# First version of a five-pass graph-attention and layer-norm kernel in raw Bass, with hand-placed semaphores and per-engine loops

A Trainium2 kernel in raw Bass, reviewed for correctness before it was run.

## The reference

~~~python
import numpy as np
import jax
import jax.numpy as jnp
def _softmax(x, axis=-1):
    return jax.nn.softmax(x, axis=axis)
def _gelu(x):
    return jax.nn.gelu(x, approximate=True)
def _silu(x):
    return jax.nn.silu(x)
def _sigmoid(x):
    return jax.nn.sigmoid(x)
def _layernorm(x, axis=-1, eps=1e-05):
    m = jnp.mean(x, axis=axis, keepdims=True)
    v = jnp.var(x, axis=axis, keepdims=True)
    return (x - m) / jnp.sqrt(v + eps)
def _scatter_add(tgt, idx, src, axis=0):
    return tgt.at[idx].add(src)
def _segment_sum(src, seg, n):
    return jax.ops.segment_sum(src, seg, n)
kernel_name = 'mk_adj_resnorm_d4_adj_r2_5a3117'
def setup_inputs(seed: int=0):
    np.random.seed(seed)
    _w = jnp.asarray
    def _rec_inputs():
        import jax
        import jax.numpy as jnp
        _gk = jax.random.key(seed)
        x = -0.001547 + 1.001 * jax.random.normal(jax.random.fold_in(_gk, 1), (8192, 64), jnp.float32)
        _a = jax.random.bernoulli(jax.random.fold_in(_gk, 2), 0.000244141, (8192, 8192))
        _a = jnp.logical_or(_a, jnp.swapaxes(_a, -1, -2))
        _a = jnp.logical_or(_a, jnp.eye(8192, dtype=bool))
        adj = _a.astype(jnp.int32)
        return (x, adj)
    x, adj = _rec_inputs()
    def _L0_gnn_setup():
        import jax, jax.numpy as jnp
        import numpy as np
        N = 2048
        C = 64
        GDEP = 2
        HID = 32
        ALPHA = 0.2
        NEG_INF = jnp.float32(-9000000000000000.0)
        def _gat_layer(h, adj_mask, W_l, lw, lb, a):
            Wh = h @ W_l
            L1, L2 = (lw[:C], lw[C:])
            u = Wh @ L1 @ a
            v = Wh @ L2 @ a
            c = lb @ a
            e = jax.nn.leaky_relu(u + v.T + c, negative_slope=ALPHA)
            scores = jnp.where(adj_mask, e, NEG_INF)
            att = jax.nn.softmax(scores, axis=1)
            return jax.nn.elu(att @ Wh)
        key = jax.random.key(seed)
        ks = jax.random.split(key, 8)
        x = jax.random.normal(ks[0], (N, C), jnp.float32)
        adj = jax.random.randint(ks[1], (N, N), 0, 2, jnp.int32)
        W = jax.random.normal(ks[2], (GDEP, C, C), jnp.float32) / np.sqrt(C)
        lin_w = jax.random.normal(ks[3], (GDEP, 2 * C, HID), jnp.float32) / np.sqrt(2 * C)
        lin_b = jnp.zeros((GDEP, HID), jnp.float32)
        attn = jax.random.normal(ks[4], (GDEP, HID, 1), jnp.float32) / np.sqrt(HID)
        mlp_w = jax.random.normal(ks[5], ((GDEP + 1) * C, C), jnp.float32) / np.sqrt((GDEP + 1) * C)
        mlp_b = jnp.zeros((C,), jnp.float32)
        return dict(x=x, adj=adj, W=W, lin_w=lin_w, lin_b=lin_b, attn=attn, mlp_w=mlp_w, mlp_b=mlp_b)
    _L0_gnn_all = _L0_gnn_setup()
    _L0_gnn_in = {k: v for k, v in _L0_gnn_all.items() if k in ('W', 'lin_w', 'lin_b', 'attn', 'mlp_w', 'mlp_b')}
    del _L0_gnn_all
    def _L1_gnn_setup():
        import jax, jax.numpy as jnp
        import numpy as np
        N = 10000
        F = 64
        O = 64
        key = jax.random.key(seed)
        k1, k2, k3 = jax.random.split(key, 3)
        x = jax.random.normal(k1, (N, F), dtype=jnp.float32)
        adj = jax.random.randint(k2, (N, N), 0, 2, dtype=jnp.int32)
        stdv = float(np.sqrt(6.0 / (2 * F + O)))
        weight = jax.random.uniform(k3, (2 * F, O), dtype=jnp.float32, minval=-stdv, maxval=stdv)
        bias = jnp.zeros((O,), dtype=jnp.float32)
        return {'x': x, 'adj': adj, 'weight': weight, 'bias': bias}
    _L1_gnn_all = _L1_gnn_setup()
    _L1_gnn_in = {k: v for k, v in _L1_gnn_all.items() if k in ('weight', 'bias')}
    del _L1_gnn_all
    def _L2_gnn_setup():
        import jax, jax.numpy as jnp
        import numpy as np
        N = 6144
        IN_C = 64
        OUT_C = 64
        NEG_INF = -1000000000.0
        key = jax.random.key(seed)
        k1, k2, k3, k4 = jax.random.split(key, 4)
        x = jax.random.normal(k1, (N, IN_C), dtype=jnp.float32)
        edge_index = jax.random.randint(k2, (N, N), 0, 2, dtype=jnp.int32)
        weight_w = jax.random.normal(k3, (IN_C, OUT_C), dtype=jnp.float32) * (1.0 / np.sqrt(IN_C))
        weight_a = jax.random.normal(k4, (2 * OUT_C, 1), dtype=jnp.float32) * (1.0 / np.sqrt(OUT_C))
        bias = jnp.zeros((OUT_C,), dtype=jnp.float32)
        return {'x': x, 'edge_index': edge_index, 'weight_w': weight_w, 'weight_a': weight_a, 'bias': bias}
    _L2_gnn_all = _L2_gnn_setup()
    _L2_gnn_in = {k: v for k, v in _L2_gnn_all.items() if k in ('weight_w', 'weight_a', 'bias')}
    del _L2_gnn_all
    def _L3_gnn_setup():
        import jax, jax.numpy as jnp
        import numpy as np
        ALPHA = 0.2
        NEG_INF = -9000000000000000.0
        key = jax.random.key(seed)
        k1, k2, k3, k4 = jax.random.split(key, 4)
        N, F_IN, F_OUT = (512, 64, 64)
        h = jax.random.normal(k1, (N, F_IN), dtype=jnp.float32)
        adj = jax.random.randint(k2, (N, N), 0, 2, dtype=jnp.int32)
        lim_W = 1.414 * np.sqrt(6.0 / (F_IN + F_OUT))
        W = jax.random.uniform(k3, (F_IN, F_OUT), minval=-lim_W, maxval=lim_W, dtype=jnp.float32)
        lim_a = 1.414 * np.sqrt(6.0 / (2 * F_OUT + 1))
        a = jax.random.uniform(k4, (2 * F_OUT, 1), minval=-lim_a, maxval=lim_a, dtype=jnp.float32)
        return {'h': h, 'adj': adj, 'W': W, 'a': a}
    _L3_gnn_all = _L3_gnn_setup()
    _L3_gnn_in = {k: v for k, v in _L3_gnn_all.items() if k in ('W', 'a')}
    del _L3_gnn_all
    return {'x': x, 'adj': adj, 'L0_gnn_W': _L0_gnn_in['W'], 'L0_gnn_lin_w': _L0_gnn_in['lin_w'], 'L0_gnn_lin_b': _L0_gnn_in['lin_b'], 'L0_gnn_attn': _L0_gnn_in['attn'], 'L0_gnn_mlp_w': _L0_gnn_in['mlp_w'], 'L0_gnn_mlp_b': _L0_gnn_in['mlp_b'], 'L1_gnn_weight': _L1_gnn_in['weight'], 'L1_gnn_bias': _L1_gnn_in['bias'], 'L2_gnn_weight_w': _L2_gnn_in['weight_w'], 'L2_gnn_weight_a': _L2_gnn_in['weight_a'], 'L2_gnn_bias': _L2_gnn_in['bias'], 'L3_gnn_W': _L3_gnn_in['W'], 'L3_gnn_a': _L3_gnn_in['a']}
def reference(x, adj, L0_gnn_W, L0_gnn_lin_w, L0_gnn_lin_b, L0_gnn_attn, L0_gnn_mlp_w, L0_gnn_mlp_b, L1_gnn_weight, L1_gnn_bias, L2_gnn_weight_w, L2_gnn_weight_a, L2_gnn_bias, L3_gnn_W, L3_gnn_a):
    import jax
    import jax.numpy as jnp
    def _L0_gnn_ref(x, adj, W, lin_w, lin_b, attn, mlp_w, mlp_b):
        import jax, jax.numpy as jnp
        import numpy as np
        N = 2048
        C = 64
        GDEP = 2
        HID = 32
        ALPHA = 0.2
        NEG_INF = jnp.float32(-9000000000000000.0)
        def _gat_layer(h, adj_mask, W_l, lw, lb, a):
            Wh = h @ W_l
            L1, L2 = (lw[:C], lw[C:])
            u = Wh @ L1 @ a
            v = Wh @ L2 @ a
            c = lb @ a
            e = jax.nn.leaky_relu(u + v.T + c, negative_slope=ALPHA)
            scores = jnp.where(adj_mask, e, NEG_INF)
            att = jax.nn.softmax(scores, axis=1)
            return jax.nn.elu(att @ Wh)
        mask = adj > 0
        h = x
        outs = [h]
        for i in range(GDEP):
            h = ALPHA * x + (1.0 - ALPHA) * _gat_layer(h, mask, W[i], lin_w[i], lin_b[i], attn[i])
            outs.append(h)
        ho = jnp.concatenate(outs, axis=-1)
        return ho @ mlp_w + mlp_b
    def _L1_gnn_ref(x, adj, weight, bias):
        import jax, jax.numpy as jnp
        import numpy as np
        N = 10000
        F = 64
        O = 64
        a = (adj == 1).astype(x.dtype)
        deg = jnp.sum(a, axis=1, keepdims=True)
        x1 = a @ x / deg
        n_x = jnp.concatenate([x1, x], axis=1)
        return n_x @ weight + bias
    def _L2_gnn_ref(x, edge_index, weight_w, weight_a, bias):
        import jax, jax.numpy as jnp
        import numpy as np
        N = 6144
        IN_C = 64
        OUT_C = 64
        NEG_INF = -1000000000.0
        wh = x @ weight_w
        a_src = weight_a[:OUT_C, 0]
        a_dst = weight_a[OUT_C:, 0]
        e = (wh @ a_src)[:, None] + (wh @ a_dst)[None, :]
        e = jax.nn.leaky_relu(e, negative_slope=0.01)
        scores = jnp.where(edge_index > 0, e, NEG_INF)
        attention = jax.nn.softmax(scores, axis=1)
        out = attention @ wh
        return out + bias
    def _L3_gnn_ref(h, adj, W, a):
        import jax, jax.numpy as jnp
        import numpy as np
        ALPHA = 0.2
        NEG_INF = -9000000000000000.0
        F_OUT = W.shape[1]
        Wh = h @ W
        a1, a2 = (a[:F_OUT, 0], a[F_OUT:, 0])
        e = (Wh @ a1)[:, None] + (Wh @ a2)[None, :]
        e = jax.nn.leaky_relu(e, negative_slope=ALPHA)
        scores = jnp.where(adj > 0, e, jnp.float32(NEG_INF))
        attention = jax.nn.softmax(scores, axis=1)
        h_prime = attention @ Wh
        return jax.nn.elu(h_prime)
    x = _layernorm(x + _L0_gnn_ref(x, adj, L0_gnn_W, L0_gnn_lin_w, L0_gnn_lin_b, L0_gnn_attn, L0_gnn_mlp_w, L0_gnn_mlp_b), axis=-1)
    x = _layernorm(x + _L1_gnn_ref(x, adj, L1_gnn_weight, L1_gnn_bias), axis=-1)
    x = _layernorm(x + _L2_gnn_ref(x, adj, L2_gnn_weight_w, L2_gnn_weight_a, L2_gnn_bias), axis=-1)
    x = _layernorm(x + _L3_gnn_ref(x, adj, L3_gnn_W, L3_gnn_a), axis=-1)
    return x
_drawn_inputs = setup_inputs
def setup_inputs(seed=0):
    import zlib
    import numpy as np
    out = dict(_drawn_inputs(seed))
    spreads = {'L0_gnn_lin_b': (0.0, 0.8),
     'L0_gnn_mlp_b': (0.0, 0.1),
     'L1_gnn_bias': (0.0, 0.1),
     'L2_gnn_bias': (0.0, 0.1)}
    factors = {}
    for name, (base, spread) in spreads.items():
        noise = np.random.default_rng([zlib.crc32(name.encode()), seed]).standard_normal(out[name].shape)
        drawn = base * np.exp(spread * noise) if base else spread * noise
        out[name] = jnp.asarray(drawn.astype(out[name].dtype))
    for name, factor in factors.items():
        out[name] = (out[name] * factor).astype(out[name].dtype)
    return out
~~~

## The kernel

A first version; none has passed the check yet.

The kernel keeps all 8192 nodes resident in SBUF. It runs four GAT passes and one mean-aggregation pass over a dense int32 adjacency, streamed in half-row tiles. Each pass projects the nodes through one packed weight block, and each GAT pass broadcasts the destination scores with a ones-times-diagonal matmul. Masked softmax rows are then built, transposed on the PE and multiplied by a table that carries a ones column for the denominator. Five engine programs overlap through double-buffered `s`, `pt`, `xt` and PSUM banks, with semaphore counts that run on across layers.

~~~python
from contextlib import ExitStack
import numpy as np
import concourse.bass as bass
from concourse import mybir
F32 = mybir.dt.float32
BF16 = mybir.dt.bfloat16
I32 = mybir.dt.int32
ALU = mybir.AluOpType
ACT = mybir.ActivationFunctionType
AX = mybir.AxisListType.X
P = 128
N = 8192
C = 64
NT = N // P
TC = C + 2
RC = TC + C
UT = 4
NU = NT // UT
GT = 8
NG = NT // GT
HALF = N // 2
TB = 4
NB = NT // TB
NEG = 9.0e15
EPS = 1e-5
HID = 32
L0_MIX = 0.2
SLOPE = [0.2, 0.2, None, 0.01, 0.2]
NL = len(SLOPE)
MLP2 = NL * RC
WT = MLP2 + C
A2 = WT + 4 * (C + 1)
LT = A2 + 4
AV = LT + 2 * 2 * C
LB = AV + 2
BLOB = LB + 2 * (C + 1)
WT_OF = {0: 0, 1: 1, 3: 2, 4: 3}
class Count:
    def __init__(self, sem):
        self.sem, self.base, self.turn, self.per, self.k = sem, 0, 0, 0, 0
    def loop(self, turn, per):
        self.base, self.turn, self.per, self.k = self.base + self.k, turn, per, 0
    def end(self, turns):
        assert self.k == self.per, (self.k, self.per)
        self.base, self.turn, self.per, self.k = self.base + turns * self.per, 0, 0, 0
    def at(self):
        return self.turn * self.per + (self.base + self.k) if self.per else self.base + self.k
def build(nc, x_in, adj_in, blob_in, out):
    adj_t = adj_in.rearrange("(t p) j -> t p j", p=P)
    with ExitStack() as ctx:
        def sb(name, shape, dt):
            return ctx.enter_context(nc.sbuf_tensor(name, shape, dt))
        def sem(name):
            return ctx.enter_context(nc.semaphore(name))
        x = sb("nodes", [P, NT, C], F32)
        res = sb("res", [P, NT, C], F32)
        hid = sb("hid", [P, NT, C], F32)
        tab = sb("tab", [P, NT, TC], F32)
        own = sb("own", [P, NT], F32)
        w = sb("w", [P, BLOB], F32)
        ident = sb("ident", [P, P], F32)
        ones = sb("ones", [P, P], F32)
        xt = sb("xt", [C + 1, 2, UT * P], F32)
        a2 = sb("a2", [C, 2, 2], F32)
        stat = sb("stat", [P, NT], F32)
        mean = sb("mean", [P, NT], F32)
        vb = sb("vb", [P, N], F32)
        adjb = sb("adjb", [P, 2, HALF], I32)
        s = sb("s", [P, 2, N], F32)
        pt = sb("pt", [P, 2, TB * P], F32)
        stage = pt[:, :, 0:UT * C].rearrange("p b (k c) -> p b k c", c=C)
        nmax = sb("nmax", [P, 2], F32)
        rden = sb("rden", [P, 2], F32)
        ps = ctx.enter_context(nc.psum_tensor("ps", [P, 8, 512], F32))
        big = s[:, :, :].rearrange("p a (t c) -> p (a t) c", c=C)
        sqs = big[:, 0:NT, :]
        x_loaded = sem("x_loaded")
        w_loaded = sem("w_loaded")
        const_made = sem("const_made")
        vec_const = sem("vec_const")
        w_mm = sem("w_mm")
        w_cp = sem("w_cp")
        staged = sem("staged")
        t_turned = sem("t_turned")
        xt_copied = sem("xt_copied")
        proj_done = sem("proj_done")
        proj_used = sem("proj_used")
        nodes_ready = sem("nodes_ready")
        diag_made = sem("diag_made")
        vb_summed = sem("vb_summed")
        vb_ready = sem("vb_ready")
        adj_loaded = [sem("adj_loaded0"), sem("adj_loaded1")]
        adj_used = sem("adj_used")
        z_ready = sem("z_ready")
        max_ready = sem("max_ready")
        p_ready = sem("p_ready")
        m_ready = sem("m_ready")
        p_turned = sem("p_turned")
        pt_copied = sem("pt_copied")
        pt_used = sem("pt_used")
        agg_used = sem("agg_used")
        vec_step = sem("vec_step")
        elu_in = sem("elu_in")
        elu_exp = sem("elu_exp")
        var_ready = sem("var_ready")
        std_ready = sem("std_ready")
        out_stored = sem("out_stored")
        block = ctx.enter_context(nc.Block())
        GATS = [l for l in range(NL) if SLOPE[l] is not None]
        STAGES = [0, 1, None, 2, 3, 4]
        def gats_before(l):
            return sum(k < l for k in GATS)
        def stages_before(l):
            return STAGES.index(l)
        @block.sync
        def _(sp):
            sp.dma_start(x[:, :, :], x_in.rearrange("(t p) c -> p t c", p=P)).then_inc(x_loaded, 16)
            sp.dma_start(w[0:C + 1, :], blob_in).then_inc(w_loaded, 16)
            for l in range(NL):
                def load(t):
                    for h in range(2):
                        if not (l == 0 and isinstance(t, int) and t == 0):
                            sp.wait_ge(adj_used, (t + (l * NT - 1)) * 2 + h + 1)
                        sp.dma_start(adjb[:, h, :], adj_t[bass.ds(t, 1), :, h * HALF:(h + 1) * HALF].rearrange(
                            "a p j -> p (a j)")).then_inc(adj_loaded[h], 16)
                load(0)
                with sp.Fori(1, NT) as t:
                    load(t)
            sp.wait_ge(nodes_ready, NL + 1)
            sp.dma_start(out.rearrange("(t p) c -> p t c", p=P), x[:, :, :]).then_inc(out_stored, 16)
            sp.wait_ge(out_stored, 16)
        @block.gpsimd
        def _(pool):
            pool.memset(ident[:, :], 0.0).then_inc(const_made, 1)
            pool.memset(ones[:, :], 1.0).then_inc(const_made, 1)
            pool.memset(tab[:, :, C + 1:C + 2], 1.0).then_inc(const_made, 1)
            pool.wait_ge(const_made, 3)
            pool.memset(xt[C:C + 1, :, :], 1.0).then_inc(const_made, 1)
            pool.wait_ge(const_made, 4)
            pool.affine_select(out=ident[:, :], in_=ident[:, :], compare_op=ALU.not_equal, fill=1.0,
                               base=0, pattern=[[-1, P]], channel_multiplier=1).then_inc(const_made, 1)
        @block.tensor
        def _(pe):
            pe.wait_ge(w_loaded, 16)
            pe.wait_ge(const_made, 5)
            for l in range(2):
                for k in range(2):
                    mm = pe.matmul(ps[0:C, 0, 2 * l + k:2 * l + k + 1], w[0:HID, LT + (2 * l + k) * C:LT + (2 * l + k + 1) * C],
                                   w[0:HID, AV + l:AV + l + 1], start=True, stop=True)
            mm.then_inc(w_mm, 1)
            pe.wait_ge(w_cp, 1)
            for l in GATS:
                o = ps[0:C + 1, 1 + WT_OF[l], 0:2]
                rhs = a2[:, l, :] if l < 2 else w[0:C, A2 + 2 * (l - 3):A2 + 2 * (l - 2)]
                lhs = w[0:C, WT + WT_OF[l] * (C + 1):WT + (WT_OF[l] + 1) * (C + 1)]
                mm = pe.matmul(o, lhs, rhs, start=True, stop=(l >= 2))
                if l < 2:
                    mm = pe.matmul(ps[0:C + 1, 1 + WT_OF[l], 1:2], w[0:HID, LB + l * (C + 1):LB + (l + 1) * (C + 1)],
                                   w[0:HID, AV + l:AV + l + 1], start=False, stop=True)
            mm.then_inc(w_mm, 1)
            pe.wait_ge(x_loaded, 16)
            pe.wait_ge(w_cp, 2)
            def turn(base, q, b, first):
                if not first:
                    pe.wait_ge(xt_copied, q + (base - 1))
                pe.wait_ge(staged, q + (base + 1))
                for k in range(UT):
                    mm = pe.matmul(ps[0:C, b, k * P:(k + 1) * P], stage[:, b, k, :], ident[:, :], start=True, stop=True)
                mm.then_inc(t_turned, 1)
            def product(n, base, q, b, first):
                pe.wait_ge(xt_copied, q + (base + 1))
                if not first:
                    pe.wait_ge(proj_used, q + (base - 1))
                l = STAGES[n]
                for k in range(UT):
                    o = ps[:, 2 + 2 * b + k // 2, :]
                    lhs = xt[:, b, k * P:(k + 1) * P]
                    if l is None:
                        mm = pe.matmul(o[:, (k % 2) * RC:(k % 2) * RC + C], lhs, w[0:C + 1, MLP2:MLP2 + C],
                                       start=True, stop=True)
                    else:
                        mm = pe.matmul(o[:, (k % 2) * RC:(k % 2 + 1) * RC], lhs, w[0:C + 1, l * RC:(l + 1) * RC],
                                       start=True, stop=True)
                mm.then_inc(proj_done, 1)
            def project(n):
                base = n * NU
                turn(base, 0, 0, n == 0)
                turn(base, 1, 1, n == 0)
                product(n, base, 0, 0, n == 0)
                product(n, base, 1, 1, n == 0)
                with pe.Fori(1, NU // 2) as i:
                    for b in range(2):
                        turn(base, 2 * i + b, b, False)
                    for b in range(2):
                        product(n, base, 2 * i + b, b, False)
            def spread(l):
                base = gats_before(l) * NU
                pe.wait_ge(proj_used, (stages_before(l) + 1) * NU)
                def unit(q, b, first):
                    pe.wait_ge(diag_made, q + (base + 1))
                    if not first:
                        pe.wait_ge(vb_ready, q + (base - 1))
                    pe.matmul(ps[:, b, :], ones[:, :], pt[:, b, :], start=True, stop=True).then_inc(vb_summed, 1)
                unit(0, 0, l == 0)
                unit(1, 1, l == 0)
                with pe.Fori(1, NU // 2) as i:
                    for b in range(2):
                        unit(2 * i + b, b, False)
                pe.wait_ge(vb_ready, base + NU)
            def aggregate(l):
                if SLOPE[l] is not None:
                    spread(l)
                else:
                    pe.wait_ge(proj_used, (stages_before(l) + 1) * NU)
                def tile(t, b, first):
                    if SLOPE[l] is None:
                        pe.wait_ge(m_ready, t + 1)
                    else:
                        pe.wait_ge(p_ready, t + (gats_before(l) * NT + 1))
                    tb = t * NB + l * NT * NB
                    def turned(g):
                        if not (first and g < 2):
                            pe.wait_ge(pt_copied, tb + (g - 1))
                        for k in range(TB):
                            j = g * TB + k
                            mm = pe.transpose(ps[:, g % 2, k * P:(k + 1) * P], s[:, b, j * P:(j + 1) * P], ident[:, :])
                        mm.then_inc(p_turned, 1)
                    def summed(g):
                        pe.wait_ge(pt_copied, tb + (g + 1))
                        for k in range(TB):
                            j = g * TB + k
                            mm = pe.matmul(ps[:, 2 + b, 0:TC], pt[:, g % 2, k * P:(k + 1) * P], tab[:, j, :],
                                           start=(j == 0), stop=(j == NT - 1))
                        mm.then_inc(pt_used, 1)
                    turned(0)
                    if not (l == 0 and isinstance(t, int) and t < 2):
                        pe.wait_ge(agg_used, t + (l * NT - 1))
                    for g in range(NB):
                        if g + 1 < NB:
                            turned(g + 1)
                        summed(g)
                tile(0, 0, l == 0)
                tile(1, 1, False)
                with pe.Fori(1, NT // 2) as i:
                    for b in range(2):
                        tile(2 * i + b, b, False)
            for n, l in enumerate(STAGES):
                project(n)
                if l is not None:
                    aggregate(l)
        @block.scalar
        def _(act):
            def project(n):
                base = n * NU
                src = hid if n in (1, 2) else x
                def put(q, b, first):
                    if not first:
                        act.wait_ge(t_turned, q + (base - 1))
                    act.activation(stage[:, b, :, :], src[:, bass.ds(q * UT, UT), :], ACT.Copy).then_inc(staged, 1)
                def unit(q, b, first):
                    act.wait_ge(t_turned, q + (base + 1))
                    if not first:
                        act.wait_ge(proj_done, q + (base - 1))
                    act.activation(xt[0:C, b, :], ps[0:C, b, :], ACT.Copy).then_inc(xt_copied, 1)
                if n > 0:
                    act.wait_ge(nodes_ready, n)
                else:
                    act.wait_ge(x_loaded, 16)
                put(0, 0, n == 0)
                put(1, 1, n == 0)
                unit(0, 0, n == 0)
                put(2, 0, False)
                unit(1, 1, n == 0)
                with act.Fori(1, NU // 2 - 1) as i:
                    for b in range(2):
                        put(2 * i + (b + 1), 1 - b, False)
                        unit(2 * i + b, b, False)
                put(NU - 1, 1, False)
                unit(NU - 2, 0, False)
                unit(NU - 1, 1, False)
            def aggregate(l):
                gat = SLOPE[l] is not None
                gb = gats_before(l) * NT
                if gat:
                    base = gats_before(l) * NU
                    with act.Fori(0, NU // 2) as i:
                        for b in range(2):
                            act.wait_ge(vb_summed, 2 * i + (base + b + 1))
                            act.activation(vb[:, bass.ds((2 * i + b) * UT * P, UT * P)], ps[:, b, :], ACT.Copy).then_inc(vb_ready, 1)
                    act.wait_ge(vb_ready, base + NU)
                def scores(t, b, first):
                    if not first:
                        act.wait_ge(pt_used, (t + (l * NT - 1)) * NB)
                    act.activation(s[:, b, :], vb[:, :], ACT.Identity, bias=own[:, bass.ds(t, 1)]).then_inc(z_ready, 1)
                def tile(t, b, first):
                    if gat:
                        act.wait_ge(max_ready, t + (gb + 1))
                        act.activation(s[:, b, :], s[:, b, :], ACT.Exp, bias=nmax[:, b:b + 1]).then_inc(p_ready, 1)
                    tb = t * NB + l * NT * NB
                    for g in range(NB):
                        act.wait_ge(p_turned, tb + (g + 1))
                        if not (first and g < 2):
                            act.wait_ge(pt_used, tb + (g - 1))
                        act.activation(pt[:, g % 2, :], ps[:, g % 2, :], ACT.Copy).then_inc(pt_copied, 1)
                if gat:
                    scores(0, 0, True)
                    scores(1, 1, True)
                tile(0, 0, l == 0)
                if gat:
                    scores(2, 0, False)
                tile(1, 1, False)
                with act.Fori(1, NT // 2 - 1) as i:
                    for b in range(2):
                        if gat:
                            scores(2 * i + (b + 1), 1 - b, False)
                        tile(2 * i + b, b, False)
                if gat:
                    scores(NT - 1, 1, False)
                tile(NT - 2, 0, False)
                tile(NT - 1, 1, False)
            elus = 0
            lns = 0
            for n, l in enumerate(STAGES):
                project(n)
                if l is not None:
                    aggregate(l)
                if l in (0, 1, 4):
                    elus += 1
                    act.wait_ge(elu_in, elus)
                    act.activation(big[:, 0:NT, :], big[:, 0:NT, :], ACT.Exp).then_inc(elu_exp, 1)
                if l not in (0, 1):
                    lns += 1
                    act.wait_ge(var_ready, lns)
                    act.activation(stat[:, :], stat[:, :], ACT.Sqrt).then_inc(std_ready, 1)
        @block.vector
        def _(dve):
            step = Count(vec_step)
            def link(ins):
                ins.then_inc(vec_step, 1)
                step.k += 1
                dve.wait_ge(vec_step, step.at())
            dve.wait_ge(w_loaded, 16)
            dve.wait_ge(w_mm, 1)
            dve.tensor_copy(a2[:, :, :], ps[0:C, 0, 0:4].rearrange("p (l k) -> p l k", l=2)).then_inc(w_cp, 1)
            dve.wait_ge(w_mm, 2)
            for l in GATS:
                cp = dve.tensor_copy(w[0:C + 1, l * RC + C:l * RC + TC], ps[0:C + 1, 1 + WT_OF[l], 0:2])
            cp.then_inc(w_cp, 1)
            dve.wait_ge(x_loaded, 16)
            dve.wait_ge(const_made, 5)
            def project(n):
                l = STAGES[n]
                base = n * NU
                with dve.Fori(0, NU // 2) as i:
                    for b in range(2):
                        q = 2 * i + b
                        dve.wait_ge(proj_done, q + (base + 1))
                        r = res[:, bass.ds(q * UT, UT), :].rearrange("p (a k) c -> p a k c", k=2)
                        xs = x[:, bass.ds(q * UT, UT), :].rearrange("p (a k) c -> p a k c", k=2)
                        both = ps[:, 2 + 2 * b:4 + 2 * b, 0:2 * RC].rearrange("p a (k c) -> p a k c", k=2)
                        if l is None:
                            dve.tensor_tensor(r, both[:, :, :, 0:C], r, ALU.add).then_inc(proj_used, 1)
                            continue
                        dve.tensor_copy(tab[:, bass.ds(q * UT, UT), 0:C + 1].rearrange("p (a k) c -> p a k c", k=2),
                                        both[:, :, :, 0:C + 1])
                        dve.tensor_copy(own[:, bass.ds(q * UT, UT)].rearrange("p (a k) -> p a k", k=2),
                                        both[:, :, :, C + 1])
                        dve.tensor_tensor(r, both[:, :, :, TC:RC], r if n == 1 else xs, ALU.add).then_inc(proj_used, 1)
                dve.wait_ge(proj_used, base + NU)
            def aggregate(l):
                gat = SLOPE[l] is not None
                if gat:
                    base = gats_before(l) * NU
                    def diagonals(q, b, first):
                        if not first:
                            dve.wait_ge(vb_summed, q + (base - 1))
                        for k in range(UT):
                            d = dve.tensor_scalar(pt[:, b, k * P:(k + 1) * P], ident[:, :],
                                                  tab[:, bass.ds(q * UT + k, 1), C:C + 1].rearrange(
                                                      "p a c -> p (a c)"), None, ALU.mult)
                        d.then_inc(diag_made, 1)
                    diagonals(0, 0, l == 0)
                    diagonals(1, 1, l == 0)
                    with dve.Fori(1, NU // 2) as i:
                        for b in range(2):
                            diagonals(2 * i + b, b, False)
                def edges(t, b):
                    if gat:
                        dve.wait_ge(z_ready, t + (gats_before(l) * NT + 1))
                        link(dve.scalar_tensor_tensor(out=s[:, b, :], in0=s[:, b, :], scalar=SLOPE[l], in1=s[:, b, :],
                                                      op0=ALU.mult, op1=ALU.max))
                    elif not (isinstance(t, int) and t < 2):
                        dve.wait_ge(pt_used, (t + (l * NT - 1)) * NB)
                    for h in range(2):
                        dve.wait_ge(adj_loaded[h], t * 16 + (l * NT + 1) * 16)
                        sh = s[:, b, h * HALF:(h + 1) * HALF]
                        if gat:
                            m = adjb[:, h, :].bitcast(F32)
                            link(dve.tensor_scalar(m, adjb[:, h, :], 0, NEG, ALU.is_gt, ALU.mult))
                            dve.scalar_tensor_tensor(out=sh, in0=m, scalar=-NEG, in1=sh,
                                                     op0=ALU.add, op1=ALU.add).then_inc(adj_used, 1)
                        else:
                            dve.tensor_scalar(sh, adjb[:, h, :], 1, None, ALU.is_equal).then_inc(adj_used, 1)
                    dve.wait_ge(adj_used, t * 2 + (l * NT * 2 + 2))
                    if gat:
                        dve.tensor_reduce(nmax[:, b:b + 1], s[:, b, :], AX, ALU.max, negate=True).then_inc(max_ready, 1)
                    else:
                        dve.tensor_copy(nmax[:, b:b + 1], ones[:, 0:1]).then_inc(m_ready, 1)
                def divided(t, b):
                    dve.wait_ge(pt_used, (t + (l * NT + 1)) * NB)
                    link(dve.reciprocal(rden[:, b:b + 1], ps[:, 2 + b, C + 1:TC]))
                    dve.tensor_scalar(hid[:, bass.ds(t, 1), :].rearrange("p a c -> p (a c)"), ps[:, 2 + b, 0:C],
                                      rden[:, b:b + 1], None, ALU.mult).then_inc(agg_used, 1)
                edges(0, 0)
                edges(1, 1)
                divided(0, 0)
                with dve.Fori(1, NT // 2) as i:
                    step.loop(i - 1, 2 * (4 if gat else 1))
                    for b in range(2):
                        edges(2 * i + b, b)
                        divided(2 * i + (b - 1), 1 - b)
                    step.end(NT // 2 - 1)
                divided(NT - 1, 1)
                dve.wait_ge(agg_used, (l + 1) * NT)
            def elu(k):
                e = big[:, 0:NT, :]
                dve.tensor_scalar(e, hid[:, :, :], 0.0, None, ALU.min).then_inc(elu_in, 1)
                dve.wait_ge(elu_exp, k)
                link(dve.scalar_tensor_tensor(out=hid[:, :, :], in0=hid[:, :, :], scalar=0.0, in1=e,
                                              op0=ALU.max, op1=ALU.add))
            def mixed():
                link(dve.tensor_scalar(big[:, 0:NT, :], x[:, :, :], L0_MIX, L0_MIX - 1.0, ALU.mult, ALU.add))
                dve.scalar_tensor_tensor(out=hid[:, :, :], in0=hid[:, :, :], scalar=1.0 - L0_MIX, in1=big[:, 0:NT, :],
                                         op0=ALU.mult, op1=ALU.add).then_inc(nodes_ready, 1)
            def normed(k):
                bc = [P, NT, C]
                link(dve.tensor_reduce(mean[:, :], res[:, :, :], AX, ALU.add))
                link(dve.tensor_scalar(mean[:, :], mean[:, :], -1.0 / C, None, ALU.mult))
                link(dve.tensor_tensor(res[:, :, :], res[:, :, :], mean[:, :].unsqueeze(2).to_broadcast(bc), ALU.add))
                link(dve.tensor_tensor(sqs, res[:, :, :], res[:, :, :], ALU.mult))
                link(dve.tensor_reduce(stat[:, :], sqs, AX, ALU.add))
                dve.tensor_scalar(stat[:, :], stat[:, :], 1.0 / C, EPS, ALU.mult, ALU.add).then_inc(var_ready, 1)
                dve.wait_ge(std_ready, k)
                link(dve.reciprocal(mean[:, :], stat[:, :]))
                dve.tensor_tensor(x[:, :, :], res[:, :, :], mean[:, :].unsqueeze(2).to_broadcast(bc),
                                  ALU.mult).then_inc(nodes_ready, 1)
            project(0)
            aggregate(0)
            elu(1)
            mixed()
            project(1)
            aggregate(1)
            elu(2)
            mixed()
            project(2)
            normed(1)
            for l in (2, 3, 4):
                dve.wait_ge(nodes_ready, l + 1)
                project(l + 1)
                aggregate(l)
                if l == 4:
                    elu(3)
                    link(dve.scalar_tensor_tensor(out=res[:, :, :], in0=hid[:, :, :], scalar=-1.0, in1=res[:, :, :],
                                                  op0=ALU.add, op1=ALU.add))
                else:
                    link(dve.tensor_tensor(res[:, :, :], hid[:, :, :], res[:, :, :], ALU.add))
                normed(l)
def packed(i):
    f = {k: np.asarray(v) for k, v in i.items()}
    blob = np.zeros((C + 1, BLOB), np.float32)
    tables = [f["L0_gnn_W"][0], f["L0_gnn_W"][1], f["L1_gnn_weight"][:C], f["L2_gnn_weight_w"], f["L3_gnn_W"]]
    rest = [f["L0_gnn_mlp_w"][:C], f["L0_gnn_mlp_w"][C:2 * C], f["L1_gnn_weight"][C:], None, None]
    bias = [f["L0_gnn_mlp_b"], None, f["L1_gnn_bias"], f["L2_gnn_bias"], None]
    for l in range(NL):
        blob[:C, l * RC:l * RC + C] = tables[l]
        if rest[l] is not None:
            blob[:C, l * RC + TC:(l + 1) * RC] = rest[l]
        if bias[l] is not None:
            blob[C, l * RC + TC:(l + 1) * RC] = bias[l]
        if l in WT_OF:
            blob[:C, WT + WT_OF[l] * (C + 1):WT + WT_OF[l] * (C + 1) + C] = tables[l].T
    blob[:C, MLP2:MLP2 + C] = f["L0_gnn_mlp_w"][2 * C:]
    for k, a in enumerate((f["L2_gnn_weight_a"], f["L3_gnn_a"])):
        blob[:C, A2 + 2 * k] = a[C:, 0]
        blob[:C, A2 + 2 * k + 1] = a[:C, 0]
    for l in range(2):
        blob[:HID, LT + 2 * l * C:LT + (2 * l + 1) * C] = f["L0_gnn_lin_w"][l, C:].T
        blob[:HID, LT + (2 * l + 1) * C:LT + (2 * l + 2) * C] = f["L0_gnn_lin_w"][l, :C].T
        blob[:HID, AV + l] = f["L0_gnn_attn"][l, :, 0]
        blob[:HID, LB + l * (C + 1) + C] = f["L0_gnn_lin_b"][l]
    return blob
def kernel(x, adj, **weights):
    import concourse.bacc as bacc
    from concourse.bass_utils import run_bass_kernel_spmd
    arrays = {
        "x": np.ascontiguousarray(x),
        "adj": np.ascontiguousarray(adj),
        "weights": packed(weights),
    }
    nc = bacc.Bacc("TRN2", target_bir_lowering=False, num_devices=1)
    args = [nc.dram_tensor(n, a.shape, mybir.dt.from_np(a.dtype), kind="ExternalInput").ap() for n, a in arrays.items()]
    out = nc.dram_tensor("result", (N, C), F32, kind="ExternalOutput").ap()
    build(nc, *args, out)
    return run_bass_kernel_spmd(nc, [arrays], core_ids=[0]).results[0]["result"]
~~~

## The check

The check is the build for the chip, then a run in the instruction-level simulator with its race detector on. The run must end, and the outputs must be finite and agree with the reference within bounds. The ways it can end:

A. it passes
B. a data race: two accesses to the same memory (SBUF, PSUM or DRAM) that nothing orders, a PSUM bank conflict among them
C. a semaphore race: a wait that different increments can meet, or an increment or clear that is not ordered with a wait and can change what the wait sees
D. deadlock or hang: instructions wait on each other for ever, whether the build finds the cycle, the simulator stops, or the run times out
E. NaN or inf turns up in an output or on the way
F. wrong values: finite, but they differ from the reference by more than the check allows
G. a read of memory that was never written or still holds another tile's data, or an access out of bounds
H. the build refuses the kernel: no space, an operand or instruction that the hardware rules do not allow, or a check of the builder such as low-precision accumulation
I. the chip stops the program with an error

## The review, before the run

**SBUF.** Bytes per partition:
- `nodes`, `res` and `hid` take 49152, and `tab` takes 16896.
- `w` takes 5464 (BLOB is 1366), and `xt` takes 4096.
- `vb` and `adjb` take 32768 each, `s` takes 65536 and `pt` takes 4096.
- The small tensors add 1824.

The total is 212600. The Trainium skill's SBUF page leaves about 208 KiB (212992) on trn2. The margin is at most a few hundred bytes, and smaller with 32-byte rounding. It fits, but a few builder constants at coarse alignment would exhaust it.

**Adjacency.** `load` waits `(t + (l * NT - 1)) * 2 + h + 1` on `adj_used`. That is exactly the count after the previous tile's half `h`. The increment sits on the last reader of `adjb`. Each half has its own `adj_loaded[h]`, with one DMA in flight at a time.

**Projection.** Each double buffer waits for its use two units back:
- `put` waits on `t_turned`, and `turn` on `xt_copied`.
- `unit` waits on `proj_done`, and `product` on `proj_used`, each at `q + (base - 1)`.

The scalar loop covers puts 3 to 14 and units 2 to 13, and the head and tail supply the rest, so there are 16 of each. `stage` aliases `pt`. Later stages start behind `nodes_ready >= n`, which follows the vector engine's wait for all of `pt_used`.

**Spread.** `diag_made`, `vb_summed` and `vb_ready` advance 16 per GAT layer, with bases from `gats_before`. The PE waits `vb_ready, base + NU` before banks 0 and 1 take transposes.

**Aggregation.** `scores(t)` waits `(t + l*NT - 1) * NB`, so tile t-2 has left `s[:, b]`. Transposes alternate banks 0 and 1 against `pt_copied`. Sums alternate banks 2 and 3 against `agg_used >= t + l*NT - 1`. Scalar reads only banks 0 and 1. After setup, vector reads only banks 2 to 5. No bank is shared unordered.

In the GAT passes `nmax[:, b]` is rewritten only after `z_ready(t)`, which follows the exp of t-2 in scalar program order. No cycle appears: `divided(0)` precedes `edges(2)`, and `scores(2)` needs only tile 0's `pt_used`.

**Same-engine reads after writes.** The Trainium skill's VectorE page says DRAIN does not make these safe. Every chain uses `link` or a self-wait: leaky relu, mask, reciprocal, ELU and the normalisation steps. `Count` holds: a GAT iteration has 2 × (3 + 1) = 8 links and the mean pass has 2, over 31 turns. Layer 0 has 7 before the loop, 248 inside and 1 after.

**Aliasing of `big` onto `s`.** Vector writes it only after waiting for the layer's full `pt_used`. The next `scores` follows `nodes_ready`. The mean pass writes `s` after the linked `sqs` reduce.

**Counts.** `nodes_ready` reaches 6. The scalar and vector programs agree on 3 `elu_exp` and 4 `std_ready`.

**Values.**
- Column 0 of the folded vectors is the destination score, and column 1 is the source score plus `lin_b @ a` through the ones row.
- `(m - NEG) + s` is exact on edges because both constants round alike.
- `mixed` absorbs the ELU's -1 as `L0_MIX - 1.0`, and layer 4 uses `scalar=-1.0`.
- All arithmetic is fp32.

**Uninitialised reads.** `xt` row 64 and `tab` column 65 are memset behind `const_made`. All 512 columns are written before each full-bank copy.

**Doubtful places.** In setup, the first matmul for layers 0 and 1 opens columns 0:2 with `stop=False`, and only column 1:2 receives the closing matmul. The Trainium skill's PSUM page says `last_mm` changes nothing, so the data is right. Only an extra rule on groups would object.

Register-offset pointer scalars, such as `bias=own[:, bass.ds(t, 1)]`, and merges of size-1 dimensions depend on the builder. The SBUF margin deserves the least trust.

Chances: A 0.66, B 0.06, C 0.02, D 0.03, E 0.02, F 0.05, G 0.03, H 0.12, I 0.01.

Forecast: A

## The result

The version passed the check.

## Why

No run with a part left out is shown, so what follows rests on the code and on one pass.

**Transpose ring.** Scalar copies bank `g % 2` only after `act.wait_ge(p_turned, tb + (g + 1))`. The PE sums a group only after `pe.wait_ge(pt_copied, tb + (g + 1))`. These two waits are the only cover for their reads. With `tb + g` in the second, the PE could read `pt[:, g % 2, :]` before the copy of group g: a race (not run).

The waits against reuse are covered twice. In PE order, `turned(g + 1)` follows `summed(g - 1)`, which already waited for the same `pt_copied` count that `turned(g + 1)` asks for. NB is 16, an even number, so the parity of the two slots carries over from tile to tile.

**Score slots.** `scores(t)` stands after the scalar engine's tile t-2, which waited for every transpose of that tile, and it also waits `(t + (l * NT - 1)) * NB`. A larger count would hang. `scores(2, 0, False)` stands before `tile(1, 1, False)` in the scalar program. Without the `- 1` it would wait for tile 1's sums, which need copies made only in that later call (not run).

**Aggregate banks.** Tile t reopens bank `2 + b` after `agg_used` reaches `t + (l * NT - 1)`, so tile t-2 has been divided. The vector program also places `divided` of t-2 before `edges` of t.

**Adjacency.** The wait `(t + (l * NT - 1)) * 2 + h + 1` is the only thing that keeps the next DMA off a half still being read. Without the `h` term, half 1 could be overwritten once half 0 had been used (not run). Each half has its own load semaphore and one load in flight, so partial DMA increments cannot mix.

**Vector chains.** The in-place mask is linked before it is read. `dve.wait_ge(adj_used, t * 2 + (l * NT * 2 + 2))` stands before the maximum. A GAT trip makes 8 links, and `assert self.k == self.per` stops a miscounted trip while the program is being built.

**Stage boundaries.** `stage` shares `pt`, and `big` shares `s`. Vector ends each pass with `dve.wait_ge(agg_used, (l + 1) * NT)`, having waited for all of `pt_used`. `nodes_ready` then releases the scalar engine, and `staged` the PE.

**Numbers.** The mask adds `-NEG` first (`op0=ALU.add`) and the score second. On an edge the two large terms cancel exactly. Added in the other order, scores of ordinary size would vanish beside 9e15 in fp32, and all edges of a row would weigh the same (not run). The copy into `tab` stops at `0:C + 1`, so the column of ones at `C + 1` survives as the softmax denominator. With `0:TC` it would hold the source score.

**Builder.** The pass shows that the 212600 bytes fit, that the bank opened with `stop=False` over two columns and closed over one is accepted, and that the register-offset operands build.

The evidence does not settle which of the doubled waits the race detector needs, how far the result lies inside the bounds, or how much SBUF is really left.

## On a chip

A simulator pass leaves open how ScalarE's `Exp` and `Sqrt` and the fp32 matmuls round on hardware, since every softmax and every layer norm goes through them. It also leaves open the real timing of the five engines and the DMAs. The code orders accesses by counts rather than by time, so nothing printed predicts a failure, but no chip run is shown.

## The review in hindsight

The forecast was right. The step that decided it was working the waits out as counts and then placing them in code order: "`divided(0)` precedes `edges(2)`, and `scores(2)` needs only tile 0's `pt_used`" closes one possible deadlock. The link count of 8 per GAT trip over 31 turns closes the self-wait arithmetic.

The least trust went to the SBUF margin, which was a fair doubt: the sum is correct and the build accepted it. The split `stop` flag and the register-offset operands were also rightly left as open questions and not called faults.

One thing could be sharper. The review lists the reuse waits without saying which are the only cover. Many are repeats, such as the `pt_copied` wait in `turned`. Among the waits that alone order a pair of accesses are the read-side waits on `p_turned` and `pt_copied`, the `proj_used` wait in `product`, the `vb_ready` wait in the PE's spread loop, and the `adj_used` wait before each load. Separating the two kinds shows where a count too low by one would matter.

## What to carry to other kernels

In a kernel with hand-placed semaphores, write each ring's wait as "which unit has finished", then check it twice: once against the buffer it protects, and once against where the producer of that count stands in the waiter's own program. Sort the waits into those that alone order a pair of accesses and those that repeat an order already given, and spend the most care on the first kind. Where buffers share memory across stages, look for one wait that drains every reader before the next stage is released. When a large mask constant is added in fp32, check that it cancels before the small value joins.
